# A change to a kernel

A Trainium2 kernel in raw Bass. Each change is traced through the code before it is run; then its result is given, and at the end why.

## The inputs

From the reference program:

~~~python
kernel_name = 'mk_decoder_postln_d1_seqx_r8_d7e14a'
~~~

The reference program's inputs, by name, type and shape:

~~~text
x: float32 [2, 512, 128]
ctx_1024: float32 [2, 154, 128]
L0_attn_wq: float32 [128, 128]
L0_attn_wk: float32 [128, 128]
L0_attn_wv: float32 [128, 128]
L0_attn_in_proj_w: float32 [384, 128]
L0_attn_in_proj_b: float32 [384]
L0_attn_out_w: float32 [128, 128]
L0_attn_out_b: float32 [128]
L0_xattn_Wq: float32 [128, 128]
L0_xattn_bq: float32 [128]
L0_xattn_Wk: float32 [128, 128]
L0_xattn_bk: float32 [128]
L0_xattn_Wv: float32 [128, 128]
L0_xattn_bv: float32 [128]
L0_xattn_Wo: float32 [128, 128]
L0_xattn_bo: float32 [128]
L0_ffn_wg: float32 [8, 128]
L0_ffn_w1: float32 [8, 256, 128]
L0_ffn_w3: float32 [8, 256, 128]
L0_ffn_w2: float32 [8, 128, 256]
~~~

## The kernel

This version passes the check below. Parts that the changes do not touch are left out, as marked.

~~~python
import numpy as np
import concourse.bass as bass
from concourse import mybir
from contextlib import ExitStack
FP32 = mybir.dt.float32
BF16 = mybir.dt.bfloat16
FP32R = mybir.dt.float32r
U32 = mybir.dt.uint32
ALU = mybir.AluOpType
ACT = mybir.ActivationFunctionType
AX = mybir.AxisListType
B, S, D = 2, 512, 128
SC = 154
H, HD = 16, 8
G = 4
NG = H // G
QT = S // 128
E, I = 8, 256
FT = E * I // 128
WC = 4
PARTS = 3
ROWS = 3 * HD
KR = ROWS + 2
TAIL = SC - 128
NEG = -1e30
BIG = 3e38
SCALE = float(np.float32(HD) ** np.float32(-0.5))
EPS = 1e-5
NU = 2 * B * NG
W_A = {n: i for i, n in enumerate(["wq", "wk", "wv", "iq", "iqs", "ik", "iks", "iv", "ivs", "out"])}
W_X = {n: i for i, n in enumerate(["q", "qs", "k", "ks", "v", "o"])}
C_CA, C_SA = 0, S
C_FR = 2 * S
C_MASK = C_FR + 5 * 128
C_ONE = C_MASK + S
C_CQ = C_ONE + 4
C_SQ = C_CQ + S
C_CK, C_SK = C_SQ + S, C_SQ + S + SC
C_ID = C_SK + SC
C_IOTA = C_ID + 128
C_POW = C_IOTA + E
NC32 = C_POW + QT
FR_QH, FR_QL, FR_KH, FR_KL, FR_ID = range(5)
H_ID, H_SEL = 0, 128
NC16 = H_SEL + E * 128
def unit(u):
    return u // (B * NG), u // NG % B, u % NG
def unit_of(st, b, g):
    return (st * B + b) * NG + g
def a_fills(u):
    if unit(u)[0] == 0:
        kinds = (((0, 0), (1, 128)), ((2, 0),), ((3, 0),))
    else:
        kinds = (((0, 0), (1, SC)), ((2, 0), (3, SC)))
    return [(j, tiles) for tiles in kinds for j in range(G)]
def b_fills(u):
    if unit(u)[0] == 0:
        kinds = (((0, 0),), ((1, 0), (3, S - 128)), ((2, 0),))
        return [tuple((kt, j, c) for kt, c in tiles) for tiles in kinds for j in range(G)]
    return [((0, j, 0),) for j in range(G)] + [((1, None, 0),)]
def exps_of(u, kt):
    if unit(u)[0] == 0:
        return {0: range(4), 1: range(4, 8), 3: range(4, 8), 2: range(8, 12)}[kt]
    return {0: range(4), 1: [4]}[kt]
def po_bank(u):
    return u % 2 if u < NU - NG else 1
def masks(u, kt):
    return 2 * QT * u + {0: 2, 1: 4, 3: 6, 2: 8}[kt]
PART = {("q", 0): 0, ("k", 0): 1, ("q", 1): 2, ("k", 1): 3, ("c",): 4, ("x", 0): 5, ("x", 1): 6}
def part_users(n):
    key = [k for k, v in PART.items() if v == n][0]
    if key == ("c",):
        return [("SC", (g,)) for g in range(NG)]
    if key[0] == "k":
        return [("SK", (key[1], g)) for g in range(NG)]
    return [("SQ", (int(key[0] == "x"), key[1], g)) for g in range(NG)]
RINGS = {
# ... lines 78 to 83 left out
LATENCY = {"PE": 0.22, "ACT": 0.17, "DVE": 0.15, "POOL": 0.18, "SP": 0.1, "LOAD": 0.1}
def tasks():
    table = {}
    chains = {}
    def add(kind, args, stages, deps=(), late=(), after=0.0, chain=True):
        item = (kind, args)
        waits = [(0, d) for d in deps] + list(late)
        if chain and kind in chains:
            prev = chains[kind]
            for n, (engine, _) in enumerate(stages):
                waits += [(n, (prev, m)) for m, (e, _) in enumerate(table[prev][0]) if e == engine]
        chains[kind] = item
        table[item] = (stages, waits, after)
# ... lines 97 to 104 left out
    for b in range(B):
        for n, w in enumerate("qkv"):
            late = []
            if 3 * b + n >= 2:
                m = 3 * b + n - 2
                late.append((1, ((("H", (m // 3, "qk"[m % 3])) if m % 3 < 2 else ("VH", (m // 3,))), 0)))
            add("U", (b, w), [("PE", 0.86), (ROPE[b, w], ROPE_US[ROPE[b, w]])], [("LOAD", (b,))], late)
        for w in "qk":
            n = PART[w, b]
            late = [(1, (item, 0)) for item in (part_users(n - 2) if n >= 2 else [])]
            add("H", (b, w), [("PE", 1.72), ("ACT", 0.6), (LOW[b], LOW_US[LOW[b]])], [("U", (b, w)), ("LOAD", (1,))], late)
        for g in range(NG):
            add("SQ", (0, b, g), [("PE", 0.4), (COPY["SQ", 0, b, g], COPY_US[COPY["SQ", 0, b, g]])], [("H", (b, "q")), ("FR", ())])
            add("SK", (b, g), [("PE", 0.4), (COPY["SK", b, g], COPY_US[COPY["SK", b, g]])], [("H", (b, "k")), ("FR", ())])
        add("VH", (b,), [("PE", 1.72), ("DVE", 0.6)], [("U", (b, "v")), ("LOAD", (1,))])
    add("XB", (), [("POOL", 2.3)], [("LOAD", (3,))])
    add("CK", (), [("PE", 1.03), ("DVE", 1.4), ("ACT", 0.35)], [("LOAD", (3,))], [(2, (i, 0)) for i in part_users(2)])
# ... lines 122 to 126 left out
    for u in range(NU):
        st, b, g = unit(u)
        fills = a_fills(u)
        for k, (j, tiles) in enumerate(fills):
# ... lines 131 to 148 left out
            pv = [(kt, us, [("MK", (u, kt)), ("VH", (b,))]) for kt, us in ((0, 0.86), (1, 0.65), (3, 0.22), (2, 0.43))]
        else:
            pv = [(kt, 0.86, [("B", (u, exps_of(u, kt)[-1])), ("CV", ())]) for kt in range(2)]
        back = 2 if u < NU - NG else 1
        for kt, us, deps in pv:
            if u >= back:
                deps.append(("POC", (u - back,)))
            add("PV", (u, kt), [("PE", us)], deps)
        add("POC", (u,), [("ACT", 0.49)], [("PV", (u, 2 if st == 0 else 1))] + ([("OT", (u - 2,))] if u >= 2 else []))
        add("OT", (u,), [("PE", 0.44), (NORM, NORM_US)], [("POC", (u,)), ("LOAD", (3,))],
            [(1, ("ONT", row(u - 1)))] if g == 0 and u else [])
        if g < NG - 1:
            continue
# ... lines 162 to 166 left out
        if st == 0:
# ... lines 168 to 170 left out
                [("XT", (st, b)), ("CK2", ()) if b == 0 else ("CQ2", (0,))], [(2, (item, 0)) for item in users])
            add("CQ2", (b,), [("DVE", 0.6)], [("CQ", (b,))])
            for gg in range(NG):
                add("SQ", (1, b, gg), [("PE", 0.4), (COPY["SQ", 1, b, gg], COPY_US[COPY["SQ", 1, b, gg]])], [("CQ2", (b,))],
                    [(1, (("MT", (unit_of(0, b, gg),)), 0))])
        else:
            add("XT", (st, b), [("PE", 0.44), ("ACT", 1.0), ("DVE", 0.6)], [("LNX", (st, b))])
# ... lines 178 to 187 left out
    for n in range(B * E):
# ... lines 189 to 191 left out
        for n in (2 * n, 2 * n + 1):
# ... lines 193 to 197 left out
                [("XT", (1, b)), ("WS", (WC - 1,)), ("BC", (b, e))], late)
            add("F3", (b, f), [("PE", 0.69), ("DVE", 0.6)],
                [(("F1", (b, f)), 0), ("WS", (2 * WC - 1,))] + ([("F2", tile(n - 4))] if n >= 4 else []), [(1, ("F1", (b, f)))])
            add("F2", (b, f), [("PE", 0.86)], [("F3", (b, f)), ("POC", (NU - NG - 2 if b == 0 else NU - 1,)), ("W2", ())])
    for b in range(B):
        add("YE", (b,), [("ACT", 0.49)], [("F2", (b, FT - 1)), (("OP", (1, 1)), 0)] + ([(("YT", (0,)), 0)] if b else []))
        add("YT", (b,), [("PE", 0.44), ("DVE", 0.75)], [("YE", (b,))], [(1, ("LNX", (1, 1) if b == 0 else (2, 0)))])
# ... lines 205 to 208 left out
def schedule(table):
    last = lambda item: (item, len(table[item][0]) - 1)
    before, behind = {}, {}
    for item, (stages, waits, after) in table.items():
# ... lines 213 to 224 left out
    engine = {(item, n): stage[0] for item, (stages, _, _) in table.items() for n, stage in enumerate(stages)}
# ... lines 226 to 236 left out
    fills = {ring: [] for ring in RINGS}
    ends, orders, free = {}, {}, {}
    missing = {key: len(keys) for key, keys in before.items()}
    ready = {key: 0.0 for key, n in missing.items() if n == 0}
    while ready:
        best = None
        for key, est in ready.items():
            begin = max(est, free.get(engine[key], 0.0))
            item, n = key
            if n == 0 and item[0] in ring_of:
                ring, banks, _ = ring_of[item[0]]
                held = fills[ring][-2:] if banks == 2 else fills[ring][-2:-1]
                if any(k not in ends for k in held):
                    continue
                begin = max([begin] + [ends[k] + LATENCY[engine[k]] for k in held])
# ... lines 252 to 256 left out
        item, n = key
# ... lines 258 to 266 left out
            if missing[other] == 0:
                ready[other] = max(ends[k] + l for k, l in before[other])
    return orders, ends
ROPE_US = {"DVE": 1.2, "POOL": 2.5}
ROPE = {(b, w): "DVE" for b in range(B) for w in "qkv"}
LOW_US = {"DVE": 0.67, "POOL": 1.3}
LOW = {0: "DVE", 1: "DVE"}
NORM, NORM_US = "DVE", 0.55
COPY_US = {"ACT": 0.5, "POOL": 1.1}
COPY = {("SQ", st, b, g): "ACT" for st in range(2) for b in range(B) for g in range(NG)}
COPY.update({("SK", b, g): "ACT" for b in range(B) for g in range(NG)})
AHEAD = 3
WARM = 10
ORDER, ENDS = schedule(tasks())
def fill_numbers(kinds):
    numbers, n = {}, 0
    for item in ORDER["PE"]:
        if item[0] in kinds:
            numbers[item] = n
            n += kinds[item[0]][0]
    return numbers
FILL = {ring: fill_numbers(kinds) for ring, kinds in RINGS.items()}
JOB = FILL["J"]
def layer_kernel(nc, xt_d, x_d, ctxt_d, wa_d, wx_d, wg_d, bcol_d, brow_d, c32_d, c16_d, w1_d, w3_d, w2_d, out_d):
    ctx = ExitStack()
    with ctx:
        def sb(name, shape, dt=FP32):
            return ctx.enter_context(nc.sbuf_tensor(name, shape, dt))
        def shared(name, shape, dt=FP32):
            early = nc.sbuf_tensor(name, shape, dt)
            tile = early.__enter__()
            early.__exit__(None, None, None)
            return tile
        def sem(name):
            return ctx.enter_context(nc.semaphore(name))
# ... lines 302 to 309 left out
        c32 = sb("c32", [128, NC32])
# ... lines 311 to 327 left out
        w2 = sb("w2", [128, FT * 128])
# ... lines 329 to 333 left out
        warm = shared("warm", [128, 512], BF16)
        prob = sb("prob", [128, 2, 5 * S])
        prob_more = shared("prob_more", [128, 2, 5 * S])
        silu = sb("silu", [128, 2, S])
        gated = sb("gated", [128, 2, S])
        wbc = sb("wbc", [128, 2, S])
        hid = sb("hid", [128, 4, S])
        po_sb = sb("po_sb", [128, 2, S])
        rec = sb("rec", [128, 2, QT, G])
        onorm = sb("onorm", [128, QT, D])
        ot_sb = sb("ot_sb", [128, S])
        junk = sb("junk", [128, 2, S], BF16)
        z = sb("z", [128, QT, D])
        stats = sb("stats", [128, QT, 6])
        mv = sb("mv", [128, QT, 2])
# ... lines 349 to 355 left out
        yT = ot_sb[:, :]
        ident = c32[:, C_ID:C_ID + 128]
        iden16 = c16[:, H_ID:H_ID + 128]
        psA = [ctx.enter_context(nc.psum_tensor(f"psA{i}", [128, 512], FP32)) for i in range(2)]
        psB = [ctx.enter_context(nc.psum_tensor(f"psB{i}", [128, 512], FP32)) for i in range(2)]
        psO = [ctx.enter_context(nc.psum_tensor(f"psO{i}", [128, 512], FP32)) for i in range(2)]
        psJ = [ctx.enter_context(nc.psum_tensor(f"psJ{i}", [128, 512], FP32)) for i in range(2)]
        s_x0 = sem("s_x0")
        s_x1 = sem("s_x1")
        s_ca = sem("s_ca")
# ... lines 366 to 379 left out
        s_frr = sem("s_frr")
        s_xb = sem("s_xb")
        j_full = sem("j_full")
        j_done = [sem("j_done0"), sem("j_done1")]
        s_hi = sem("s_hi")
        s_lo = sem("s_lo")
        s_cres = sem("s_cres")
        s_kt = sem("s_kt")
        s_a = sem("s_a")
        a_done = [sem("a_done0"), sem("a_done1")]
        s_mp = sem("s_mp")
        s_b = sem("s_b")
        b_done = [sem("b_done0"), sem("b_done1")]
        s_mk = sem("s_mk")
        s_pv = sem("s_pv")
        s_po = sem("s_po")
# ... lines 396 to 405 left out
        s_th = sem("s_th")
        s_y = sem("s_y")
        s_yT = sem("s_yT")
        s_out = sem("s_out")
        s_dve = sem("s_dve")
        s_pool = sem("s_pool")
        block = ctx.enter_context(nc.Block())
        def job_done(eng, *item):
            n = JOB[(item[0], item[1:])] + RINGS["J"][item[0]][0] - 1
            eng.wait_ge(j_done[n % 2], n // 2 + 1)
        def job_filled(eng, item):
            eng.wait_ge(j_full, JOB[item] + RINGS["J"][item[0]][0])
        def fill_done(eng, ring, items):
            done = a_done if ring == "A" else b_done
            last = {}
            for item in items:
                n = FILL[ring][item]
                last[n % 2] = max(last.get(n % 2, 0), n // 2 + 1)
            for parity, count in sorted(last.items()):
                eng.wait_ge(done[parity], count)
        def parts_read(eng, n):
            eng.wait_ge(j_full, max(JOB[item] for item in part_users(n)) + 1)
        def prob_at(u, kt, j):
            if unit(u)[0] == 0:
                half = (prob, prob_more)[j // 2]
                base = j % 2 * 1280 + [0, 512, 1024, 896][kt]
                return half[:, u % 2, base:base + S - 128 * kt]
            n = j if kt == 0 else G
            return prob[:, u % 2, n * S:(n + 1) * S]
        def parts_made(eng, n):
            eng.wait_ge(s_hi, n + 1)
            if n < PART["c",]:
                b, w = divmod(n, 2)
                job_done(eng, "H", b, "qk"[w])
            else:
                eng.wait_ge(s_lo, n - PART["c",] + 1)
        @block.sync
        def _(sp):
            sp.dma_start(xT[:, 0, :], xt_d[:, 0, :]).then_inc(s_x0, 16)
            sp.dma_start(c32[:, C_SA:C_SA + S], c32_d[:, C_SA:C_SA + S]).then_inc(s_sa, 16)
            sp.dma_start(wa[:, 3:7, :], wa_d[:, 3:7, :]).then_inc(s_iq, 16)
            sp.dma_start(c32[:, C_FR:C_MASK], c32_d[:, C_FR:C_MASK]).then_inc(s_fr, 16)
            sp.dma_start(c32[:, C_MASK:C_CQ], c32_d[:, C_MASK:C_CQ]).then_inc(s_mask, 16)
            sp.dma_start(xT[:, 1, :], xt_d[:, 1, :]).then_inc(s_x1, 16)
            sp.dma_start(c32[:, C_ID:], c32_d[:, C_ID:]).then_inc(s_id, 16)
            sp.dma_start(ctxt[:, :, :], ctxt_d).then_inc(s_rest, 16)
            sp.dma_start(wx[:, :, :], wx_d).then_inc(s_rest, 16)
            sp.dma_start(c32[:, C_CQ:C_ID], c32_d[:, C_CQ:C_ID]).then_inc(s_rest, 16)
            sp.dma_start(wg[:, :], wg_d).then_inc(s_rest, 16)
            sp.dma_start(x_tok[:, :, :, :], x_d.rearrange("b (i p) d -> p b i d", p=128)).then_inc(s_xtok, 16)
            for kind, args in ORDER["SP"]:
                if kind == "WD":
                    c, = args
                    if c >= 2:
                        sp.wait_ge(s_wl, c - 1)
                    cols = slice(c % WC * (FT * 128 // WC), (c % WC + 1) * (FT * 128 // WC))
                    sp.dma_start(stage[:, c % 2, :], (w1_d, w3_d)[c // WC][:, cols]).then_inc(s_wd[c % 2], 16)
                elif kind == "W2":
                    sp.wait_ge(s_pv, NG)
                    sp.dma_start(w2[:, :], w2_d).then_inc(s_w2, 16)
                elif kind == "OUT":
                    b, = args
                    sp.wait_ge(s_x, 4 + b + 1)
                    sp.dma_start(out_d[b].rearrange("(i p) d -> p i d", p=128), x_tok[:, b, :, :]).then_inc(s_out, 16)
            sp.wait_ge(s_out, 16 * B)
# ... lines 471 to 473 left out
            def link(ins):
                steps[0] += 1
                ins.then_inc(s_pool, 1)
                pool.wait_ge(s_pool, steps[0])
# ... lines 478 to 548 left out
        @block.tensor
        def _(pe):
            def bank(n):
                if n >= 2:
                    pe.wait_ge(j_done[n % 2], n // 2)
                return psJ[n % 2]
            def ring_bank(ring, item):
                n = FILL[ring][item]
                banks, done = (psA, a_done) if ring == "A" else (psB, b_done)
                if n >= 2:
                    pe.wait_ge(done[n % 2], n // 2)
                return banks[n % 2]
            def three_products(ps, w, b, f):
                cols = slice(128 * f, 128 * f + 128)
                w_high, w_low = w
                nc.tensor.matmul(ps[:, :], w_high[:, cols], x_high[:, b, :], start=True, stop=False)
                nc.tensor.matmul(ps[:, :], w_high[:, cols], x_low[:, b, :], start=False, stop=False)
                return nc.tensor.matmul(ps[:, :], w_low[:, cols], x_high[:, b, :], start=False, stop=True)
            def select(ps, n, g, cols, pick_high, pick_low):
                rows = slice(32 * g, 32 * g + 32)
                nc.tensor.matmul(ps, fr[rows, pick_high, :], high[rows, n % 2, cols], start=True, stop=False)
                return nc.tensor.matmul(ps, fr[rows, pick_low, :], low[rows, n % 2, cols], start=False, stop=True)
            pe.wait_ge(s_warm, 1)
            for _ in range(WARM):
                nc.tensor.matmul(psO[1][:, 0:320], warm[:, 384:512], warm[:, 0:320], start=True, stop=True)
            waited = set()
            def loaded(ready, count):
                if ready.name not in waited:
                    waited.add(ready.name)
                    pe.wait_ge(ready, count)
            for item in ORDER["PE"]:
# ... lines 580 to 682 left out
                elif kind == "PV":
# ... lines 684 to 686 left out
                    if kt == 0:
                        if st == 0 and g == 0:
                            job_done(pe, "VH", b)
                        if st == 1 and b == 0 and g == 0:
                            job_done(pe, "CV")
                        if u >= 2:
                            pe.wait_ge(s_po, u - 1 if u < NU - NG else u)
                    if st == 0:
                        pe.wait_ge(s_mk, masks(u, kt))
                        for j in range(G):
# ... lines 697 to 777 left out
                elif kind == "F2":
                    b, f = args
                    n = FT * b + f
                    if f == 0:
                        pe.wait_ge(s_po, NU - NG - 1 if b == 0 else NU)
                        pe.wait_ge(s_w2, 16)
                    fill_done(pe, "B", [("F3", (b, f))])
                    nc.tensor.matmul(psO[b][:, :], w2[:, 128 * f:128 * f + 128], hid[:, n % 4, :], start=f == 0,
                                     stop=f == FT - 1).then_inc(s_y, 1)
                elif kind == "YT":
                    b, = args
# ... lines 789 to 794 left out
        def _(act):
            def bank(n):
                act.wait_ge(j_full, n + 1)
                return psJ[n % 2]
            def free(n, ins):
                ins.then_inc(j_done[n % 2], 1)
            act.dma_start(wa[:, 0:3, :], wa_d[:, 0:3, :]).then_inc(s_x0, 16)
            act.dma_start(c32[:, C_CA:C_CA + S], c32_d[:, C_CA:C_CA + S]).then_inc(s_ca, 16)
            act.dma_start(bcol[:, :], bcol_d).then_inc(s_iq, 16)
            act.dma_start(wa[:, 7:10, :], wa_d[:, 7:10, :]).then_inc(s_iv, 16)
            act.dma_start(c16[:, :], c16_d).then_inc(s_c16, 16)
            for item in ORDER["ACT"]:
# ... lines 807 to 848 left out
                elif kind == "B":
# ... lines 850 to 859 left out
                        dst = half[:, u % 2, first:first + cols]
                    else:
                        cols, dst = S, prob_at(u, kt, j)
                    nc.scalar.activation(dst, psB[n % 2][:, 0:cols], ACT.Exp, scale=SCALE).then_inc(b_done[n % 2], 1)
                elif kind == "POC":
                    u, = args
                    act.wait_ge(s_pv, u + 1)
# ... lines 867 to 909 left out
                elif kind == "F1":
# ... lines 911 to 913 left out
                    act.wait_ge(s_a, a + 1)
                    if n >= 2:
                        act.wait_ge(s_sg, n - 1)
                    nc.scalar.activation(silu[:, n % 2, :], psA[a % 2][:, :], ACT.Tanh, scale=0.5).then_inc(s_th, 1)
                elif kind == "YE":
                    b, = args
                    act.wait_ge(s_y, FT * (b + 1))
                    if b == 0:
                        job_filled(act, ("OP", (1, 1)))
                    else:
                        job_filled(act, ("YT", (0,)))
                    nc.scalar.activation(yT, psO[b][:, :], ACT.Copy).then_inc(s_yT, 1)
        @block.vector
        def _(dve):
            steps = [0]
            def link(ins):
                steps[0] += 1
                ins.then_inc(s_dve, 1)
                dve.wait_ge(s_dve, steps[0])
            def bank(n):
                dve.wait_ge(j_full, n + 1)
                return psJ[n % 2]
            def free(n, ins):
                ins.then_inc(j_done[n % 2], 1)
            for item in ORDER["DVE"]:
                kind, args = item
                if kind == "U":
# ... lines 941 to 966 left out
                elif kind == "CK":
# ... lines 968 to 972 left out
                        ins = nc.vector.scalar_tensor_tensor(out=tw(rest[:, k, 0:B * SC]), in0=tw(ps[:, 0:B * SC]), scalar=bcol[:, 4 + k:5 + k],
                                                             in1=c32[:, c:c + SC].unsqueeze(1).to_broadcast([128, B, SC]), op0=ALU.add, op1=ALU.mult)
                        free(n + k, ins)
                    dve.wait_ge(j_done[n % 2], n // 2 + 1)
                    dve.wait_ge(j_done[(n + 1) % 2], (n + 1) // 2 + 1)
                    nc.vector.tensor_tensor(rest[:, 0, 0:B * SC], rest[:, 0, 0:B * SC], rest[:, 1, 0:B * SC], ALU.add).then_inc(s_cres, 1)
                elif kind in ("CK2", "CQ2"):
                    n = PART["c",] if kind == "CK2" else PART["x", args[0]]
# ... lines 981 to 996 left out
                elif kind == "A":
                    u, k = args
                    st, b, g = unit(u)
                    n = FILL["A"][item]
                    j, tiles = a_fills(u)[k]
                    if u == 0 and k == 0:
                        dve.wait_ge(s_mask, 16)
                    dve.wait_ge(s_a, n + 1)
                    if k == 0 and u >= 2:
                        dve.wait_ge(s_mp, u - 1)
                    if st == 0:
                        for i, c in tiles:
                            width = 128 * (i + 1)
                            last = nc.vector.tensor_tensor_reduce(
                                out=junk[:, n % 2, c:c + width], in0=psA[n % 2][:, c:c + width], in1=c32[:, C_MASK + S - width:C_MASK + S], scale=-1.0,
                                scalar=BIG, op0=ALU.add, op1=ALU.min, accum_out=negm[:, u % 2, i, j:j + 1])
                    else:
                        i = tiles[0][0]
                        last = nc.vector.tensor_reduce(negm[:, u % 2, i:i + len(tiles), j],
                                                       psA[n % 2][:, 0:len(tiles) * SC].rearrange("p (m w) -> p m w", w=SC), AX.X, ALU.max,
                                                       negate=True)
                    last.then_inc(a_done[n % 2], 1)
                elif kind == "OT":
                    u, = args
                    st, b, g = unit(u)
# ... lines 1022 to 1029 left out
                elif kind in ("OP", "YT"):
# ... lines 1031 to 1036 left out
                    res = x_tok[:, b, :, :]
                    ins = nc.vector.tensor_tensor(z[:, :, :], ps[:, :].rearrange("p (i d) -> p i d", i=QT), res, ALU.add)
                    free(JOB[item], ins)
                    dve.wait_ge(j_done[JOB[item] % 2], JOB[item] // 2 + 1)
                    if st == 1:
                        link(nc.vector.tensor_tensor(z[:, :, :], z[:, :, :], brow[:, 3:4, :].to_broadcast([128, QT, D]), ALU.add))
                elif kind == "LN":
# ... lines 1044 to 1056 left out
                elif kind == "CQ":
# ... lines 1058 to 1063 left out
                        ins = nc.vector.scalar_tensor_tensor(out=rest[:, k, :], in0=ps[:, :], scalar=bcol[:, 2 + k:3 + k],
                                                             in1=c32[:, c:c + S], op0=ALU.add, op1=ALU.mult)
                        free(n + k, ins)
                    dve.wait_ge(j_done[n % 2], n // 2 + 1)
                    dve.wait_ge(j_done[(n + 1) % 2], (n + 1) // 2 + 1)
                    nc.vector.tensor_tensor(rest[:, 0, :], rest[:, 0, :], rest[:, 1, :], ALU.add).then_inc(s_cres, 1)
                elif kind == "LG":
                    b, = args
# ... lines 1072 to 1077 left out
                    for i in range(QT):
                        last = nc.vector.max_index(tix[:, i, :], top[:, i, :], lg[:, i, :])
                    free(job, last)
                    dve.wait_ge(j_done[job % 2], job // 2 + 1)
                    link(nc.vector.tensor_copy(gsm[:, 0, :], tix[:, :, 0]))
                    link(nc.vector.tensor_copy(gsm[:, 1, :], tix[:, :, 1]))
                    nc.vector.tensor_tensor(gsm[:, 2, :], top[:, :, 1], top[:, :, 0], ALU.subtract).then_inc(s_gd, 1)
# ... lines 1085 to 1108 left out
                elif kind == "F1":
                    b, f = args
                    n = FT * b + f
                    a = FILL["A"][item]
                    dve.wait_ge(s_th, n + 1)
                    nc.vector.scalar_tensor_tensor(out=silu[:, n % 2, :], in0=silu[:, n % 2, :], scalar=1.0, in1=psA[a % 2][:, :],
                                                   op0=ALU.add, op1=ALU.mult).then_inc(a_done[a % 2], 1)
                elif kind == "F3":
                    b, f = args
                    n = FT * b + f
                    h = FILL["B"][item]
                    dve.wait_ge(s_b, h + 1)
                    dve.wait_ge(s_sg, n + 1)
                    if n >= 4:
                        dve.wait_ge(s_y, n - 3)
                    nc.vector.tensor_tensor(hid[:, n % 4, :], psB[h % 2][:, :], gated[:, n % 2, :], ALU.mult).then_inc(b_done[h % 2], 1)
def constants():
    f = np.float32
    i = np.arange(D // 2, dtype=f)
    theta = (10000.0 ** (-2.0 * (i.astype(np.float64) - 1.0) / D)).astype(f)
    ang = np.arange(S, dtype=f)[:, None] * theta[None, :]
    c, s = np.cos(ang).astype(f), np.sin(ang).astype(f)
    c32 = np.zeros((128, NC32), f)
    c32[:, C_CA:C_CA + S] = np.repeat(c, 2, axis=1).T
    sa = np.repeat(s, 2, axis=1).T.copy()
    sa[0::2] *= -1
    c32[:, C_SA:C_SA + S] = sa
    p, dim = np.arange(128), np.arange(128) % HD
    first = p - dim % HD
    for pick, rows in ((FR_QH, (0, 1)), (FR_QL, (2,)), (FR_KH, (0, 2)), (FR_KL, (1,))):
        sel = np.zeros((128, 128), f)
        for a in rows:
            sel[p, 32 * (p % 32 // HD) + HD * a + dim] = 1
        c32[:, C_FR + 128 * pick:C_FR + 128 * pick + 128] = sel
    c32[:, C_FR + 128 * FR_ID:C_FR + 128 * FR_ID + 128] = np.eye(128)
    q, k = np.arange(128)[:, None], np.arange(128)[None, :]
    c32[:, C_MASK + S - 128:C_MASK + S] = np.where(k > q, NEG, 0)
    c32[:, C_ONE] = (p % 32 >= ROWS) & (p % 32 < KR)
    inv = (1.0 / 10000.0 ** (np.arange(0, HD, 2, dtype=np.float64) / HD)).astype(f)
    sign = np.where(dim < HD // 2, -1, 1).astype(f)[:, None]
    for n, cc, cs in ((S, C_CQ, C_SQ), (SC, C_CK, C_SK)):
        t = np.arange(n, dtype=f)
        fr = np.outer(f(10.0) * (t / f(n)), inv).astype(f)
        c32[:, cc:cc + n] = np.cos(fr).astype(f).T[dim % (HD // 2)]
        c32[:, cs:cs + n] = np.sin(fr).astype(f).T[dim % (HD // 2)] * sign
    c32[:, C_ID:C_ID + 128] = np.eye(128)
    c32[:, C_IOTA:C_IOTA + E] = np.arange(E)
    c32[:, C_POW:C_POW + QT] = -0.5
    c16 = np.zeros((128, NC16), f)
    c16[:, H_ID:H_ID + 128] = np.eye(128)
    for e in range(E):
        for a in range(PARTS):
            c16[E * a + e, H_SEL + 128 * e:H_SEL + 128 * e + 128] = 1
    return c32, c16.astype(np.dtype("bfloat16"))
def kernel(**inputs):
# ... lines 1164 to 1176 left out
    c32, c16 = constants()
# ... lines 1178 to 1187 left out
    args = [nc.dram_tensor(k + "_dram", v.shape, mybir.dt.from_np(v.dtype), kind="ExternalInput").ap() for k, v in arrays.items()]
    out = nc.dram_tensor("out_dram", (B, S, D), FP32, kind="ExternalOutput").ap()
# ... lines 1190 to 1193 left out
~~~

## The check

Each version is built for the chip and then run in the instruction-level simulator with its race detector on. The run must end, and the outputs must be finite and agree with the reference within bounds. A version can fail by a data race, a semaphore race, a deadlock, NaN or inf, wrong values, a read of memory that it has not written, or a refusal by the build. The simulator fills memory that was never written with NaN and refuses most reads of bytes that still belong to an earlier tile.

## Change 1, to the kernel above

~~~diff
--- before.py
+++ after.py
@@ -43,6 +43,8 @@
 FR_QH, FR_QL, FR_KH, FR_KL, FR_ID = range(5)
 H_ID, H_SEL = 0, 128
 NC16 = H_SEL + E * 128
+SIZE = {"A": 3, "B": 2, "O": 1, "J": 2}
+Y_AFTER = (NU - NG - 2 if SIZE["O"] == 2 else NU - 1, NU - 1)
 def unit(u):
     return u // (B * NG), u // NG % B, u % NG
 def unit_of(st, b, g):
@@ -63,7 +65,9 @@
         return {0: range(4), 1: range(4, 8), 3: range(4, 8), 2: range(8, 12)}[kt]
     return {0: range(4), 1: [4]}[kt]
 def po_bank(u):
-    return u % 2 if u < NU - NG else 1
+    return u % 2 if u < NU - NG and SIZE["O"] == 2 else SIZE["O"] - 1
+def po_back(u):
+    return 2 if u < NU - NG and SIZE["O"] == 2 else 1
 def masks(u, kt):
     return 2 * QT * u + {0: 2, 1: 4, 3: 6, 2: 8}[kt]
 PART = {("q", 0): 0, ("k", 0): 1, ("q", 1): 2, ("k", 1): 3, ("c",): 4, ("x", 0): 5, ("x", 1): 6}
@@ -108,14 +112,14 @@
             if 3 * b + n >= 2:
                 m = 3 * b + n - 2
                 late.append((1, ((("H", (m // 3, "qk"[m % 3])) if m % 3 < 2 else ("VH", (m // 3,))), 0)))
-            add("U", (b, w), [("PE", 0.86), (ROPE[b, w], ROPE_US[ROPE[b, w]])], [("LOAD", (b,))], late)
+            add("U", (b, w), [("PE", 0.86), ("DVE", 1.2)], [("LOAD", (b,))], late)
         for w in "qk":
             n = PART[w, b]
             late = [(1, (item, 0)) for item in (part_users(n - 2) if n >= 2 else [])]
-            add("H", (b, w), [("PE", 1.72), ("ACT", 0.6), (LOW[b], LOW_US[LOW[b]])], [("U", (b, w)), ("LOAD", (1,))], late)
+            add("H", (b, w), [("PE", 1.72), ("ACT", 0.6), ("DVE", 0.67)], [("U", (b, w)), ("LOAD", (1,))], late)
         for g in range(NG):
-            add("SQ", (0, b, g), [("PE", 0.4), (COPY["SQ", 0, b, g], COPY_US[COPY["SQ", 0, b, g]])], [("H", (b, "q")), ("FR", ())])
-            add("SK", (b, g), [("PE", 0.4), (COPY["SK", b, g], COPY_US[COPY["SK", b, g]])], [("H", (b, "k")), ("FR", ())])
+            add("SQ", (0, b, g), [("PE", 0.4), ("ACT", 0.5)], [("H", (b, "q")), ("FR", ())])
+            add("SK", (b, g), [("PE", 0.4), ("ACT", 0.5)], [("H", (b, "k")), ("FR", ())])
         add("VH", (b,), [("PE", 1.72), ("DVE", 0.6)], [("U", (b, "v")), ("LOAD", (1,))])
     add("XB", (), [("POOL", 2.3)], [("LOAD", (3,))])
     add("CK", (), [("PE", 1.03), ("DVE", 1.4), ("ACT", 0.35)], [("LOAD", (3,))], [(2, (i, 0)) for i in part_users(2)])
@@ -149,13 +153,13 @@
             pv = [(kt, us, [("MK", (u, kt)), ("VH", (b,))]) for kt, us in ((0, 0.86), (1, 0.65), (3, 0.22), (2, 0.43))]
         else:
             pv = [(kt, 0.86, [("B", (u, exps_of(u, kt)[-1])), ("CV", ())]) for kt in range(2)]
-        back = 2 if u < NU - NG else 1
+        back = po_back(u)
         for kt, us, deps in pv:
             if u >= back:
                 deps.append(("POC", (u - back,)))
             add("PV", (u, kt), [("PE", us)], deps)
         add("POC", (u,), [("ACT", 0.49)], [("PV", (u, 2 if st == 0 else 1))] + ([("OT", (u - 2,))] if u >= 2 else []))
-        add("OT", (u,), [("PE", 0.44), (NORM, NORM_US)], [("POC", (u,)), ("LOAD", (3,))],
+        add("OT", (u,), [("PE", 0.44), ("DVE", 0.55)], [("POC", (u,)), ("LOAD", (3,))],
             [(1, ("ONT", row(u - 1)))] if g == 0 and u else [])
         if g < NG - 1:
             continue
@@ -171,7 +175,7 @@
                 [("XT", (st, b)), ("CK2", ()) if b == 0 else ("CQ2", (0,))], [(2, (item, 0)) for item in users])
             add("CQ2", (b,), [("DVE", 0.6)], [("CQ", (b,))])
             for gg in range(NG):
-                add("SQ", (1, b, gg), [("PE", 0.4), (COPY["SQ", 1, b, gg], COPY_US[COPY["SQ", 1, b, gg]])], [("CQ2", (b,))],
+                add("SQ", (1, b, gg), [("PE", 0.4), ("ACT", 0.5)], [("CQ2", (b,))],
                     [(1, (("MT", (unit_of(0, b, gg),)), 0))])
         else:
             add("XT", (st, b), [("PE", 0.44), ("ACT", 1.0), ("DVE", 0.6)], [("LNX", (st, b))])
@@ -198,7 +202,7 @@
                 [("XT", (1, b)), ("WS", (WC - 1,)), ("BC", (b, e))], late)
             add("F3", (b, f), [("PE", 0.69), ("DVE", 0.6)],
                 [(("F1", (b, f)), 0), ("WS", (2 * WC - 1,))] + ([("F2", tile(n - 4))] if n >= 4 else []), [(1, ("F1", (b, f)))])
-            add("F2", (b, f), [("PE", 0.86)], [("F3", (b, f)), ("POC", (NU - NG - 2 if b == 0 else NU - 1,)), ("W2", ())])
+            add("F2", (b, f), [("PE", 0.86)], [("F3", (b, f)), ("POC", (Y_AFTER[b],)), ("W2", ())])
     for b in range(B):
         add("YE", (b,), [("ACT", 0.49)], [("F2", (b, FT - 1)), (("OP", (1, 1)), 0)] + ([(("YT", (0,)), 0)] if b else []))
         add("YT", (b,), [("PE", 0.44), ("DVE", 0.75)], [("YE", (b,))], [(1, ("LNX", (1, 1) if b == 0 else (2, 0)))])
@@ -245,7 +249,8 @@
             item, n = key
             if n == 0 and item[0] in ring_of:
                 ring, banks, _ = ring_of[item[0]]
-                held = fills[ring][-2:] if banks == 2 else fills[ring][-2:-1]
+                n_fills = len(fills[ring])
+                held = [fills[ring][k] for k in range(n_fills - SIZE[ring], n_fills - SIZE[ring] + banks) if k >= 0]
                 if any(k not in ends for k in held):
                     continue
                 begin = max([begin] + [ends[k] + LATENCY[engine[k]] for k in held])
@@ -267,14 +272,6 @@
             if missing[other] == 0:
                 ready[other] = max(ends[k] + l for k, l in before[other])
     return orders, ends
-ROPE_US = {"DVE": 1.2, "POOL": 2.5}
-ROPE = {(b, w): "DVE" for b in range(B) for w in "qkv"}
-LOW_US = {"DVE": 0.67, "POOL": 1.3}
-LOW = {0: "DVE", 1: "DVE"}
-NORM, NORM_US = "DVE", 0.55
-COPY_US = {"ACT": 0.5, "POOL": 1.1}
-COPY = {("SQ", st, b, g): "ACT" for st in range(2) for b in range(B) for g in range(NG)}
-COPY.update({("SK", b, g): "ACT" for b in range(B) for g in range(NG)})
 AHEAD = 3
 WARM = 10
 ORDER, ENDS = schedule(tasks())
@@ -342,7 +339,7 @@
         rec = sb("rec", [128, 2, QT, G])
         onorm = sb("onorm", [128, QT, D])
         ot_sb = sb("ot_sb", [128, S])
-        junk = sb("junk", [128, 2, S], BF16)
+        junk = sb("junk", [128, SIZE["A"], S], BF16)
         z = sb("z", [128, QT, D])
         stats = sb("stats", [128, QT, 6])
         mv = sb("mv", [128, QT, 2])
@@ -356,10 +353,10 @@
         yT = ot_sb[:, :]
         ident = c32[:, C_ID:C_ID + 128]
         iden16 = c16[:, H_ID:H_ID + 128]
-        psA = [ctx.enter_context(nc.psum_tensor(f"psA{i}", [128, 512], FP32)) for i in range(2)]
-        psB = [ctx.enter_context(nc.psum_tensor(f"psB{i}", [128, 512], FP32)) for i in range(2)]
-        psO = [ctx.enter_context(nc.psum_tensor(f"psO{i}", [128, 512], FP32)) for i in range(2)]
-        psJ = [ctx.enter_context(nc.psum_tensor(f"psJ{i}", [128, 512], FP32)) for i in range(2)]
+        psA = [ctx.enter_context(nc.psum_tensor(f"psA{i}", [128, 512], FP32)) for i in range(SIZE["A"])]
+        psB = [ctx.enter_context(nc.psum_tensor(f"psB{i}", [128, 512], FP32)) for i in range(SIZE["B"])]
+        psO = [ctx.enter_context(nc.psum_tensor(f"psO{i}", [128, 512], FP32)) for i in range(SIZE["O"])]
+        psJ = [ctx.enter_context(nc.psum_tensor(f"psJ{i}", [128, 512], FP32)) for i in range(SIZE["J"])]
         s_x0 = sem("s_x0")
         s_x1 = sem("s_x1")
         s_ca = sem("s_ca")
@@ -380,16 +377,16 @@
         s_frr = sem("s_frr")
         s_xb = sem("s_xb")
         j_full = sem("j_full")
-        j_done = [sem("j_done0"), sem("j_done1")]
+        j_done = [sem(f"j_done{i}") for i in range(SIZE["J"])]
         s_hi = sem("s_hi")
         s_lo = sem("s_lo")
         s_cres = sem("s_cres")
         s_kt = sem("s_kt")
         s_a = sem("s_a")
-        a_done = [sem("a_done0"), sem("a_done1")]
+        a_done = [sem(f"a_done{i}") for i in range(SIZE["A"])]
         s_mp = sem("s_mp")
         s_b = sem("s_b")
-        b_done = [sem("b_done0"), sem("b_done1")]
+        b_done = [sem(f"b_done{i}") for i in range(SIZE["B"])]
         s_mk = sem("s_mk")
         s_pv = sem("s_pv")
         s_po = sem("s_po")
@@ -410,9 +407,10 @@
         s_dve = sem("s_dve")
         s_pool = sem("s_pool")
         block = ctx.enter_context(nc.Block())
+        def job_free(eng, n):
+            eng.wait_ge(j_done[n % SIZE["J"]], n // SIZE["J"] + 1)
         def job_done(eng, *item):
-            n = JOB[(item[0], item[1:])] + RINGS["J"][item[0]][0] - 1
-            eng.wait_ge(j_done[n % 2], n // 2 + 1)
+            job_free(eng, JOB[(item[0], item[1:])] + RINGS["J"][item[0]][0] - 1)
         def job_filled(eng, item):
             eng.wait_ge(j_full, JOB[item] + RINGS["J"][item[0]][0])
         def fill_done(eng, ring, items):
@@ -420,9 +418,9 @@
             last = {}
             for item in items:
                 n = FILL[ring][item]
-                last[n % 2] = max(last.get(n % 2, 0), n // 2 + 1)
-            for parity, count in sorted(last.items()):
-                eng.wait_ge(done[parity], count)
+                last[n % SIZE[ring]] = n // SIZE[ring] + 1
+            for place, count in sorted(last.items()):
+                eng.wait_ge(done[place], count)
         def parts_read(eng, n):
             eng.wait_ge(j_full, max(JOB[item] for item in part_users(n)) + 1)
         def prob_at(u, kt, j):
@@ -549,15 +547,16 @@
         @block.tensor
         def _(pe):
             def bank(n):
-                if n >= 2:
-                    pe.wait_ge(j_done[n % 2], n // 2)
-                return psJ[n % 2]
+                if n >= SIZE["J"]:
+                    job_free(pe, n - SIZE["J"])
+                return psJ[n % SIZE["J"]]
             def ring_bank(ring, item):
                 n = FILL[ring][item]
                 banks, done = (psA, a_done) if ring == "A" else (psB, b_done)
-                if n >= 2:
-                    pe.wait_ge(done[n % 2], n // 2)
-                return banks[n % 2]
+                place, turn = n % SIZE[ring], n // SIZE[ring]
+                if turn:
+                    pe.wait_ge(done[place], turn)
+                return banks[place]
             def three_products(ps, w, b, f):
                 cols = slice(128 * f, 128 * f + 128)
                 w_high, w_low = w
@@ -570,7 +569,7 @@
                 return nc.tensor.matmul(ps, fr[rows, pick_low, :], low[rows, n % 2, cols], start=False, stop=True)
             pe.wait_ge(s_warm, 1)
             for _ in range(WARM):
-                nc.tensor.matmul(psO[1][:, 0:320], warm[:, 384:512], warm[:, 0:320], start=True, stop=True)
+                nc.tensor.matmul(psO[-1][:, 0:320], warm[:, 384:512], warm[:, 0:320], start=True, stop=True)
             waited = set()
             def loaded(ready, count):
                 if ready.name not in waited:
@@ -689,8 +688,8 @@
                             job_done(pe, "VH", b)
                         if st == 1 and b == 0 and g == 0:
                             job_done(pe, "CV")
-                        if u >= 2:
-                            pe.wait_ge(s_po, u - 1 if u < NU - NG else u)
+                        if u >= po_back(u):
+                            pe.wait_ge(s_po, u - po_back(u) + 1)
                     if st == 0:
                         pe.wait_ge(s_mk, masks(u, kt))
                         for j in range(G):
@@ -779,10 +778,10 @@
                     b, f = args
                     n = FT * b + f
                     if f == 0:
-                        pe.wait_ge(s_po, NU - NG - 1 if b == 0 else NU)
+                        pe.wait_ge(s_po, Y_AFTER[b] + 1)
                         pe.wait_ge(s_w2, 16)
                     fill_done(pe, "B", [("F3", (b, f))])
-                    nc.tensor.matmul(psO[b][:, :], w2[:, 128 * f:128 * f + 128], hid[:, n % 4, :], start=f == 0,
+                    nc.tensor.matmul(psO[b % SIZE["O"]][:, :], w2[:, 128 * f:128 * f + 128], hid[:, n % 4, :], start=f == 0,
                                      stop=f == FT - 1).then_inc(s_y, 1)
                 elif kind == "YT":
                     b, = args
@@ -795,9 +794,9 @@
         def _(act):
             def bank(n):
                 act.wait_ge(j_full, n + 1)
-                return psJ[n % 2]
+                return psJ[n % SIZE["J"]]
             def free(n, ins):
-                ins.then_inc(j_done[n % 2], 1)
+                ins.then_inc(j_done[n % SIZE["J"]], 1)
             act.dma_start(wa[:, 0:3, :], wa_d[:, 0:3, :]).then_inc(s_x0, 16)
             act.dma_start(c32[:, C_CA:C_CA + S], c32_d[:, C_CA:C_CA + S]).then_inc(s_ca, 16)
             act.dma_start(bcol[:, :], bcol_d).then_inc(s_iq, 16)
@@ -860,7 +859,7 @@
                         dst = half[:, u % 2, first:first + cols]
                     else:
                         cols, dst = S, prob_at(u, kt, j)
-                    nc.scalar.activation(dst, psB[n % 2][:, 0:cols], ACT.Exp, scale=SCALE).then_inc(b_done[n % 2], 1)
+                    nc.scalar.activation(dst, psB[n % SIZE["B"]][:, 0:cols], ACT.Exp, scale=SCALE).then_inc(b_done[n % SIZE["B"]], 1)
                 elif kind == "POC":
                     u, = args
                     act.wait_ge(s_pv, u + 1)
@@ -914,7 +913,7 @@
                     act.wait_ge(s_a, a + 1)
                     if n >= 2:
                         act.wait_ge(s_sg, n - 1)
-                    nc.scalar.activation(silu[:, n % 2, :], psA[a % 2][:, :], ACT.Tanh, scale=0.5).then_inc(s_th, 1)
+                    nc.scalar.activation(silu[:, n % 2, :], psA[a % SIZE["A"]][:, :], ACT.Tanh, scale=0.5).then_inc(s_th, 1)
                 elif kind == "YE":
                     b, = args
                     act.wait_ge(s_y, FT * (b + 1))
@@ -922,7 +921,7 @@
                         job_filled(act, ("OP", (1, 1)))
                     else:
                         job_filled(act, ("YT", (0,)))
-                    nc.scalar.activation(yT, psO[b][:, :], ACT.Copy).then_inc(s_yT, 1)
+                    nc.scalar.activation(yT, psO[b % SIZE["O"]][:, :], ACT.Copy).then_inc(s_yT, 1)
         @block.vector
         def _(dve):
             steps = [0]
@@ -932,9 +931,9 @@
                 dve.wait_ge(s_dve, steps[0])
             def bank(n):
                 dve.wait_ge(j_full, n + 1)
-                return psJ[n % 2]
+                return psJ[n % SIZE["J"]]
             def free(n, ins):
-                ins.then_inc(j_done[n % 2], 1)
+                ins.then_inc(j_done[n % SIZE["J"]], 1)
             for item in ORDER["DVE"]:
                 kind, args = item
                 if kind == "U":
@@ -973,8 +972,8 @@
                         ins = nc.vector.scalar_tensor_tensor(out=tw(rest[:, k, 0:B * SC]), in0=tw(ps[:, 0:B * SC]), scalar=bcol[:, 4 + k:5 + k],
                                                              in1=c32[:, c:c + SC].unsqueeze(1).to_broadcast([128, B, SC]), op0=ALU.add, op1=ALU.mult)
                         free(n + k, ins)
-                    dve.wait_ge(j_done[n % 2], n // 2 + 1)
-                    dve.wait_ge(j_done[(n + 1) % 2], (n + 1) // 2 + 1)
+                    job_free(dve, n)
+                    job_free(dve, n + 1)
                     nc.vector.tensor_tensor(rest[:, 0, 0:B * SC], rest[:, 0, 0:B * SC], rest[:, 1, 0:B * SC], ALU.add).then_inc(s_cres, 1)
                 elif kind in ("CK2", "CQ2"):
                     n = PART["c",] if kind == "CK2" else PART["x", args[0]]
@@ -998,6 +997,7 @@
                     u, k = args
                     st, b, g = unit(u)
                     n = FILL["A"][item]
+                    p = n % SIZE["A"]
                     j, tiles = a_fills(u)[k]
                     if u == 0 and k == 0:
                         dve.wait_ge(s_mask, 16)
@@ -1008,14 +1008,14 @@
                         for i, c in tiles:
                             width = 128 * (i + 1)
                             last = nc.vector.tensor_tensor_reduce(
-                                out=junk[:, n % 2, c:c + width], in0=psA[n % 2][:, c:c + width], in1=c32[:, C_MASK + S - width:C_MASK + S], scale=-1.0,
+                                out=junk[:, p, c:c + width], in0=psA[p][:, c:c + width], in1=c32[:, C_MASK + S - width:C_MASK + S], scale=-1.0,
                                 scalar=BIG, op0=ALU.add, op1=ALU.min, accum_out=negm[:, u % 2, i, j:j + 1])
                     else:
                         i = tiles[0][0]
                         last = nc.vector.tensor_reduce(negm[:, u % 2, i:i + len(tiles), j],
-                                                       psA[n % 2][:, 0:len(tiles) * SC].rearrange("p (m w) -> p m w", w=SC), AX.X, ALU.max,
+                                                       psA[p][:, 0:len(tiles) * SC].rearrange("p (m w) -> p m w", w=SC), AX.X, ALU.max,
                                                        negate=True)
-                    last.then_inc(a_done[n % 2], 1)
+                    last.then_inc(a_done[p], 1)
                 elif kind == "OT":
                     u, = args
                     st, b, g = unit(u)
@@ -1037,7 +1037,7 @@
                     res = x_tok[:, b, :, :]
                     ins = nc.vector.tensor_tensor(z[:, :, :], ps[:, :].rearrange("p (i d) -> p i d", i=QT), res, ALU.add)
                     free(JOB[item], ins)
-                    dve.wait_ge(j_done[JOB[item] % 2], JOB[item] // 2 + 1)
+                    job_free(dve, JOB[item])
                     if st == 1:
                         link(nc.vector.tensor_tensor(z[:, :, :], z[:, :, :], brow[:, 3:4, :].to_broadcast([128, QT, D]), ALU.add))
                 elif kind == "LN":
@@ -1064,8 +1064,8 @@
                         ins = nc.vector.scalar_tensor_tensor(out=rest[:, k, :], in0=ps[:, :], scalar=bcol[:, 2 + k:3 + k],
                                                              in1=c32[:, c:c + S], op0=ALU.add, op1=ALU.mult)
                         free(n + k, ins)
-                    dve.wait_ge(j_done[n % 2], n // 2 + 1)
-                    dve.wait_ge(j_done[(n + 1) % 2], (n + 1) // 2 + 1)
+                    job_free(dve, n)
+                    job_free(dve, n + 1)
                     nc.vector.tensor_tensor(rest[:, 0, :], rest[:, 0, :], rest[:, 1, :], ALU.add).then_inc(s_cres, 1)
                 elif kind == "LG":
                     b, = args
@@ -1078,7 +1078,7 @@
                     for i in range(QT):
                         last = nc.vector.max_index(tix[:, i, :], top[:, i, :], lg[:, i, :])
                     free(job, last)
-                    dve.wait_ge(j_done[job % 2], job // 2 + 1)
+                    job_free(dve, job)
                     link(nc.vector.tensor_copy(gsm[:, 0, :], tix[:, :, 0]))
                     link(nc.vector.tensor_copy(gsm[:, 1, :], tix[:, :, 1]))
                     nc.vector.tensor_tensor(gsm[:, 2, :], top[:, :, 1], top[:, :, 0], ALU.subtract).then_inc(s_gd, 1)
@@ -1111,8 +1111,8 @@
                     n = FT * b + f
                     a = FILL["A"][item]
                     dve.wait_ge(s_th, n + 1)
-                    nc.vector.scalar_tensor_tensor(out=silu[:, n % 2, :], in0=silu[:, n % 2, :], scalar=1.0, in1=psA[a % 2][:, :],
-                                                   op0=ALU.add, op1=ALU.mult).then_inc(a_done[a % 2], 1)
+                    nc.vector.scalar_tensor_tensor(out=silu[:, n % 2, :], in0=silu[:, n % 2, :], scalar=1.0, in1=psA[a % SIZE["A"]][:, :],
+                                                   op0=ALU.add, op1=ALU.mult).then_inc(a_done[a % SIZE["A"]], 1)
                 elif kind == "F3":
                     b, f = args
                     n = FT * b + f
@@ -1121,7 +1121,7 @@
                     dve.wait_ge(s_sg, n + 1)
                     if n >= 4:
                         dve.wait_ge(s_y, n - 3)
-                    nc.vector.tensor_tensor(hid[:, n % 4, :], psB[h % 2][:, :], gated[:, n % 2, :], ALU.mult).then_inc(b_done[h % 2], 1)
+                    nc.vector.tensor_tensor(hid[:, n % 4, :], psB[h % SIZE["B"]][:, :], gated[:, n % 2, :], ALU.mult).then_inc(b_done[h % SIZE["B"]], 1)
 def constants():
     f = np.float32
     i = np.arange(D // 2, dtype=f)
~~~

### Trace

1. Hunks in the diff's order.
- Constants: `SIZE` (A 3, B 2, O 1, J 2) and `Y_AFTER` are new.
- `po_bank` and the new `po_back`: choice of psO bank and reuse distance.
- `tasks()`: the ROPE, LOW, COPY and NORM tables become literals; PV takes `po_back`; F2 takes `Y_AFTER[b]`.
- `schedule()`: `held` is computed from `SIZE[ring]`; the tables are deleted.
- `junk`: 2 slots become 3. The PSUM lists become 3, 2, 1 and 2 tensors.
- `j_done`, `a_done`, `b_done`: lists of SIZE length. `job_free` is new and `fill_done` is rewritten.
- PE: `bank`, `ring_bank`, warm-up in `psO[-1]`, PV wait on `s_po`, F2 wait and bank.
- ACT: psJ, psB, psA indices; YE reads `psO[b % SIZE["O"]]`.
- DVE: `job_free` in CK, OP/YT, CQ, LG; `p = n % 3` in A; F1 and F3 indices.

2. Literals against the deleted tables. `ROPE[b, w]` was always "DVE" with 1.2, `LOW[b]` DVE with 0.67, COPY always ACT with 0.5, NORM DVE with 0.55. The literals equal them, so the task graph is unchanged here. Whether left-out lines name the deleted tables cannot be told.

3. PSUM space. Each tensor is [128, 512] FP32, 2048 bytes, one bank. The sum is 3 + 2 + 1 + 2 = 8 banks, exactly the eight that the Trainium skill's PSUM page gives. `junk` grows from 2048 to 3072 bytes per partition, 1 KiB. Small.

4. Scheduler's `held`. For J or B with size 2 and one bank, n = 5: k runs over range(3, 4), fill 3, the same as `[-2:-1]`. With two banks: 3 and 4, the same as `[-2:]`. At n = 1, k = -1 is dropped, the same as the empty slice. For A, n = 7 and one bank: k = 4, the fill in bank 7 % 3 = 1. This agrees with `ring_bank`.

5. Ring A at run time. Fills 0, 1, 2 have turn 0 and do not wait. Fill 3 has place 0, turn 1 and waits `a_done[0] >= 1`, which fill 0's `last.then_inc(a_done[p], 1)` supplies. Fill 7: place 1, turn 2; fills 1 and 4 gave two increments. The consumers, DVE A (`psA[p]`), ACT F1 and DVE F1 (`psA[a % SIZE["A"]]`), use the same modulus. Every printed increment of `a_done` comes from DVE in fill order, so no other increment can meet the wait. `s_a >= n + 1` still counts fills in PE order.

6. Could the third A bank let silu be overwritten? PE may be a fill further ahead, but ACT F1 still waits `s_sg >= n - 1` before writing `silu[:, n % 2, :]`. For n = 2 that is one completed gate, tile 0's. The extra bank does not touch this.

7. `junk[:, p, ...]`: fill n and fill n - 3 share a slot. DVE's fill n waits `s_a >= n + 1`, and PE issued that fill only after `a_done[p]` covered fill n - 3. Ordered. Tiles inside one fill, such as columns 0..127 and 128..383, are disjoint.

8. `fill_done` loses its `max`. If callers list items in ascending fill order, the last assignment is the maximum. The printed caller passes one item. Other callers are left out, so nothing is claimed about them.

9. `job_free` with size 2: n = 5 gives `j_done[1] >= 3`, equal to the old text. In `bank(n)`, `job_free(pe, n - 2)` gives (n - 2) // 2 + 1 = n // 2, equal to the old count. J is unchanged. B with size 2 is likewise unchanged.

10. One psO bank through PV. NU = 16, and `po_back(u)` is always 1. PV(0) does not wait; PV(1) waits `s_po >= 1`; PV(8) waits 8; PV(15) waits 15. Each says that POC(u - 1) has read the bank. The task graph has POC(u - 1) before PV(u), so the issue order supports the waits. The warm-up in `psO[-1]` is `psO[0]`, written by PE before PV(0), also on PE; the skill's TensorE page says matmuls start and complete in program order. Closed.

11. Who next writes `psO[0]` after POC(15)? F2(0, 0): `Y_AFTER` is (15, 15), so it waits `s_po >= 16`. The last POC has read the bank. The seam between attention and the FFN for b = 0 is closed.

12. And from b = 0 to b = 1? Before the change F2 wrote `psO[b]` and YE read `psO[b]`, so the halves had banks 0 and 1. Now `b % 1` is 0 for both. F2(0, 15) finishes the sum in `psO[0]` and raises `s_y` to 16. YE(0) on ACT waits `s_y >= 16`, plus `job_filled` for OP(1, 1), then reads `psO[0]`. F2(1, 0), with `start=True`, overwrites `psO[0]`. Its waits are `s_po >= 16`, already true; `s_w2 >= 16`, already true; and `b_done` of F3(1, 0). None of them names YE(0). `s_yT`, YE's increment, is not waited on by F2.

13. Does an indirect path close it?
- Via F3(1, 0) on DVE, n = 16: it waits `s_b`, `s_sg >= 17` and `s_y >= 13`. `s_sg` leads back to ACT, through tanh F1(1, 0). That orders YE(0) only if YE(0) stands before F1(1, 0) in ACT's order. F1 of tile 16 must pass ACT, the gate, F3 and DVE before F2 of tile 16, and three A banks favour running F1 ahead. YE(0) cannot begin until F2 of tile 15 ends, so F1(1, 0) most likely comes earlier on ACT.
- Via YT(0) on PE, which transposes `yT` and so must follow YE(0): it protects only if it precedes F2(1, 0) in `ORDER["PE"]`.

14. Does the task graph force that order? F2 lists `F3 (b, f)`, `POC Y_AFTER[b]` and `W2`, plus its own chain. YE(0) and YT(0) are not among them. F2(1, 0) becomes ready from F3(1, 0), whose PE work can be done while tile 15 is finishing. YT(0) needs F2(0, 15), 0.22 latency, 0.49 on ACT and 0.17 latency, about 0.88 us later, and then a J bank. F2(1, 0) also has fifteen further F2 tasks behind it. The tie rule in `schedule` is left out, but earliest begin alone favours F2(1, 0) unless F3(1, 0) is late. A favourable placement of YT(0) remains possible.

15. Consequence where neither path holds. PE writes bank `psO[0]` on all four quadrants while ACT may read the same bank × quadrants, with nothing between them. The skill's PSUM page counts a TensorE write against a ScalarE read in one bank × quadrant as a collision. In the simulator it is a write after a read that no semaphore orders. Wrong numbers would depend on the actual timing; an ordering check does not.

16. Weighing. The rings, POC reuse and counters close. The printed fault is the shared `psO[0]` between YE(0) and F2(1, 0), with neither a wait nor a task dependency. It depends on the computed order, so it is likely rather than certain. No deadlock is seen, since no new wait points backwards. The forecast is a data race at the b = 0 to b = 1 turn.

Verdict before the run: it fails with a data race (chance of passing: 20 in 100).

### Result

The version failed with a data race.

~~~text
PsumBankConflict: PSUM bank conflict (core 0): Activation READ(psO0) and the earlier PE WRITE(psO0) both use PSUM bank 5, partitions 0-31, and nothing orders them: the earlier instruction is PE instruction #1067 and engine Activation is only synchronized with PE instructions through #1059.
Prior Instruction I-2366 :  PE Matmult wait:S[b_done0]>=77 out=[dt.float32@psO0_set:[[512, 128], [1, 512]]] in=[dt.float32@hid_set:[[2048, 128], [1, 512]], dt.float32@w2_set:[[2048, 128], [1, 128]]] start_tensor_calc=True stop_tensor_calc=False tile_size=(128, 128) tile_position=(0, 0)  update:S[s_y]++1
Current Instruction I-3145 : ACT Activation wait:S[j_full]>=96 out=[dt.float32@ot_sb_set:[[512, 128], [1, 512]]] in=[dt.float32@psO0_set:[[512, 128], [1, 512]], 0, 1, 0] func=ActivationFunctionType.Copy  update:S[s_yT]++1
~~~

## Trying a fix

Step 12 found it: PE #1067 is F2(1, 0), with `start=True`, writing `psO[0]` while YE(0), the Activation with `j_full>=96`, still has to read it. A repair must supply both YE(0)'s `s_yT` as a wait and the matching task edge.

~~~diff
--- before.py
+++ after.py
@@ -203,5 +203,6 @@
             add("F3", (b, f), [("PE", 0.69), ("DVE", 0.6)],
                 [(("F1", (b, f)), 0), ("WS", (2 * WC - 1,))] + ([("F2", tile(n - 4))] if n >= 4 else []), [(1, ("F1", (b, f)))])
-            add("F2", (b, f), [("PE", 0.86)], [("F3", (b, f)), ("POC", (Y_AFTER[b],)), ("W2", ())])
+            add("F2", (b, f), [("PE", 0.86)], [("F3", (b, f)), ("POC", (Y_AFTER[b],)), ("W2", ())]
+                + ([("YE", (b - 1,))] if b and f == 0 and SIZE["O"] == 1 else []))
     for b in range(B):
         add("YE", (b,), [("ACT", 0.49)], [("F2", (b, FT - 1)), (("OP", (1, 1)), 0)] + ([(("YT", (0,)), 0)] if b else []))
@@ -780,4 +781,6 @@
                     if f == 0:
                         pe.wait_ge(s_po, Y_AFTER[b] + 1)
+                        if b and SIZE["O"] == 1:
+                            pe.wait_ge(s_yT, b)
                         pe.wait_ge(s_w2, 16)
                     fill_done(pe, "B", [("F3", (b, f))])
~~~

F2(1, 0) now waits `s_yT >= 1`, raised when YE(0) has read the bank. YE(1) cannot raise it early, since it needs `s_y >= 32`. The task edge puts OP(1, 1), which YE(0) needs, ahead of F2(1, 0) on PE, so no deadlock is expected. The new order may expose a missing wait elsewhere, and left-out callers of `fill_done` could depend on its lost `max`. The odds still favour a pass. Chance of passing: 85 in 100.

The patched version passed the check.

The pass confirms that ordering F2(1, 0) behind YE(0) removes the conflict; the patched version was not run on a chip. The patch cures the fault and keeps the three-bank ring A and the single `psO` bank. With one bank, the second batch's first F2 cannot overlap YE(0) in any correct order. "must supply both" is not proven: `pe.wait_ge(s_yT, b)` orders the read at run time, and no run tried it without the task edge.

## Why change 1 failed

A matmul may overwrite a finished sum in a bank only if it is ordered after the read that empties the bank, by its own wait or through other waits and an engine's program order. The message reports the lack of that order: a PE write and an Activation read use one bank and the same partitions, and nothing orders them. Before the change `psO[b]` gave each batch its own bank. A chip could be harmed as well, by a collision or a lost sum, depending on timing (not run).

The trace in hindsight. The forecast was right, and step 12 decided it. Steps 13 and 14 tested the indirect paths and left the computed order open; the result settles that neither protected the read. The 0.88 us of step 14 adds up (0.22 + 0.49 + 0.17) but leaves out YE's wait for OP(1, 1), which can only delay the read further. Steps 2 and 8 left their unseen lines open; the patched version passed without restoring the `max` of `fill_done`.

To carry over. When a change makes one accumulation group overwrite another's PSUM bank, check that the first matmul of the later group is ordered after the evacuating read of the earlier one, directly or through other waits, at every seam between users of the bank.
